# A change to a kernel

A Trainium2 kernel in raw Bass. Each change is traced through the code before it is run; then its result is given, and at the end why.

## The inputs

From the reference program:

~~~python
kernel_name = 'mk_decoder_postln_d4_seqx_r4_945b3a'
~~~

The reference program's inputs, by name, type and shape:

~~~text
x: float32 [16, 128, 256]
ctx_1024: float32 [16, 128, 256]
L0_attn_qkv_w: float32 [256, 768]
L0_attn_qkv_b: float32 [768]
L0_attn_out_w: float32 [256, 256]
L0_attn_out_b: float32 [256]
L0_attn_proj: float32 [16, 16, 64]
L0_xattn_Wq: float32 [256, 256]
L0_xattn_Wk: float32 [256, 256]
L0_xattn_Wv: float32 [256, 256]
L0_ffn_ln1_w: float32 [256]
L0_ffn_ln1_b: float32 [256]
L0_ffn_in_proj_w: float32 [768, 256]
L0_ffn_in_proj_b: float32 [768]
L0_ffn_out_proj_w: float32 [256, 256]
L0_ffn_out_proj_b: float32 [256]
L0_ffn_ln2_w: float32 [256]
L0_ffn_ln2_b: float32 [256]
L0_ffn_router_w: float32 [8, 256]
L0_ffn_w1: float32 [8, 256, 512]
L0_ffn_w2: float32 [8, 512, 256]
L1_attn_norm_w: float32 [256]
L1_attn_Wq: float32 [256, 256]
L1_attn_Wk: float32 [256, 128]
L1_attn_Wv: float32 [256, 128]
L1_attn_Wo: float32 [256, 256]
L1_attn_gate: float32 []
L1_attn_log_temperature: float32 []
L1_xattn_w: float32 [1, 1, 256]
L1_xattn_u: float32 [1, 1, 256]
L1_ffn_wr: float32 [256]
L1_ffn_br: float32 []
L1_ffn_W1: float32 [8, 256, 1024]
L1_ffn_b1: float32 [8, 1024]
L1_ffn_W2: float32 [8, 1024, 256]
L1_ffn_b2: float32 [8, 256]
L2_attn_qkv_w: float32 [256, 768]
L2_attn_c1: float32 []
L2_attn_c2: float32 []
L2_attn_conv1_w: float32 [4, 1, 3]
L2_attn_gn_g: float32 [4]
L2_attn_gn_b: float32 [4]
L2_attn_conv2_w: float32 [1, 4, 3]
L2_attn_conv2_b: float32 [1]
L2_attn_ch_w1: float32 [256, 64]
L2_attn_ch_b1: float32 [64]
L2_attn_ch_w2: float32 [64, 256]
L2_attn_ch_b2: float32 [256]
L2_attn_proj_w: float32 [256, 256]
L2_attn_proj_b: float32 [256]
L2_xattn_Wq: float32 [256, 256]
L2_xattn_bq: float32 [256]
L2_xattn_Wk: float32 [256, 256]
L2_xattn_bk: float32 [256]
L2_xattn_Wv: float32 [256, 256]
L2_xattn_bv: float32 [256]
L2_xattn_Wo: float32 [256, 256]
L2_xattn_bo: float32 [256]
L2_ffn_router_w: float32 [8, 256]
L2_ffn_router_bias: float32 [8]
L2_ffn_sw1: float32 [256, 512]
L2_ffn_sw3: float32 [256, 512]
L2_ffn_sw2: float32 [512, 256]
L2_ffn_ew1: float32 [8, 256, 256]
L2_ffn_ew2: float32 [8, 256, 256]
L3_attn_in_proj_w: float32 [1024, 256]
L3_attn_conv_w: float32 [512, 1, 4]
L3_attn_conv_b: float32 [512]
L3_attn_x_proj_w: float32 [544, 512]
L3_attn_dt_proj_w: float32 [512, 512]
L3_attn_dt_proj_b: float32 [512]
L3_attn_A_log: float32 [512, 16]
L3_attn_D: float32 [512]
L3_attn_out_proj_w: float32 [256, 512]
L3_ffn_k0: bool [512, 1024]
L3_ffn_k1: bool [1024, 1024]
L3_ffn_k2: bool [1024, 256]
L3_ffn_s0: float32 []
L3_ffn_s1: float32 []
L3_ffn_s2: float32 []
~~~

## The kernel

This version passes the check below. Parts that the changes do not touch are left out, as marked.

~~~python
from contextlib import ExitStack
import concourse.bass as bass
from concourse import mybir
F32 = mybir.dt.float32
BF16 = mybir.dt.bfloat16
F32R = mybir.dt.float32r
I32 = mybir.dt.int32
U8 = mybir.dt.uint8
ALU = mybir.AluOpType
ACT = mybir.ActivationFunctionType
AX_X = mybir.AxisListType.X
P = 128
NB = 4
# ... lines 14 to 68 left out
        self.before = sb("earlier_expert", [P, EXPERTS * EXPERTS])
# ... lines 70 to 107 left out
def tiles(ap, k):
    return ap.rearrange("p (k n) -> p k n", k=k)
def seq(b):
    return slice(b * P, (b + 1) * P)
# ... lines 112 to 191 left out
class Norms:
# ... lines 193 to 198 left out
    def root(self, chain, g):
        nc, of = self.net.nc, slice(NB * g, NB * (g + 1))
# ... lines 201 to 407 left out
def of_group(g):
    return slice(NB * g, NB * (g + 1))
# ... lines 410 to 427 left out
    kind, of = (("x", g - 2), ("c", g - 1), ("y", g - 1), ("", -1))[b]
# ... lines 429 to 550 left out
def l0_attn(net, prefetch):
    nc = net.nc
    w = net.weights("l0_attn")
    wqk, wv, wo = tiles(w["wqk"], FT), tiles(w["wv"], FT), tiles(w["wo"], FT)
    proj = tiles(w["proj"], 8)
# ... lines 556 to 558 left out
    def pair_cols(i):
        return slice((i % 2) * W, (i % 2 + 1) * W)
# ... lines 561 to 564 left out
        of = (("x", (k - 8) // 2), ("y", (k - 4) // 2)) if k % 2 == 0 else (("v", k // 2 + 1), ("c", (k - 3) // 2))
# ... lines 566 to 569 left out
    with ExitStack() as sub:
# ... lines 571 to 577 left out
        slots_sb = [tiles(net.r[:, 2 * i:2 * i + 2, :].rearrange("p b d -> p (b d)"), 4) for i in range(2)]
# ... lines 579 to 589 left out
        with nc.Block() as block:
# ... lines 591 to 600 left out
            def _(pe):
# ... lines 602 to 644 left out
                def score(k):
                    src, at = prime[k // 2 % 2], seq(k % 2)
                    for u in range(2):
                        for i in range(4):
                            for j in range(2):
                                of = slice(64 * j, 64 * j + 64)
# ... lines 651 to 815 left out
def l0_xattn(net, prefetch):
    nc = net.nc
    w = net.weights("l0_xattn")
    wq, wk, wv = (tiles(w[n], FT) for n in ("wq", "wk", "wv"))
# ... lines 820 to 904 left out
def l0_ffn_attention(net, prefetch):
    nc = net.nc
    w = net.weights("l0_ffn_attention")
    wq, wk, wv, wo = (tiles(w[n], FT) for n in ("wq", "wk", "wv", "wo"))
    with ExitStack() as sub:
# ... lines 910 to 912 left out
        router = tiles(net.weights("l0_ffn_experts")["router"], FT)
        net.weights("l0_ffn_attention")
        route = net.routing
# ... lines 916 to 929 left out
        before, after = Norms(net, sb, "h", h_root), Norms(net, sb, "x", rstd_ready)
        cT = tiles(net.r[:].rearrange("p b d -> p (b d)"), FT)
        normed = net.normed_all
        last = NB * (GROUPS - 1)
        with nc.Block() as block:
# ... lines 935 to 940 left out
            def _(pe):
# ... lines 942 to 946 left out
                def work(out, kind, g, i):
                    xT = net.xT_all[:, g, :, :]
                    if kind in "hx":
                        pe.wait_ge(h_ready if kind == "h" else x_ready, NB * (g + 1))
                        return turn(out, normed[:, NB * g:NB * (g + 1), :], g, i)
# ... lines 952 to 968 left out
                    if kind == "count":
                        return route.count_pe(pe, out, of_group(g))
# ... lines 971 to 997 left out
            def _(dve):
                chain = Chain(dve, dve_steps)
                def take(src, kind, g, i):
# ... lines 1001 to 1005 left out
                    if kind == "y":
                        x1 = normed[:, NB * g + 2 * i:NB * g + 2 * i + 2, :]
# ... lines 1008 to 1015 left out
                    if kind == "count":
                        return route.take_dve(src, of_group(g))
# ... lines 1018 to 1020 left out
                def shift(g):
                    heads.wait_taken(dve, heads.number["keys", g, 0])
                    chain(nc.vector.reduce_max(mx[:, of_group(g)], prob[:], AX_X))
                    nc.vector.tensor_tensor(prob[:], prob[:], mx[:, of_group(g)].unsqueeze(2).broadcast_to(
                        [P, NB, EXPERTS]), ALU.subtract).then_inc(shifted_ready, 1)
                def choose(g):
                    of, tt = of_group(g), nc.vector.tensor_tensor
                    dve.wait_ge(weighed, g + 1)
                    chain(nc.vector.reduce_sum(total[:, of], prob[:], AX_X))
                    chain(nc.vector.reciprocal(total[:, of], total[:, of]))
                    chain(tt(prob[:], prob[:], total[:, of].unsqueeze(2).broadcast_to([P, NB, EXPERTS]), ALU.mult))
                    ranks_dve(net, chain, prob[:], greater[:], equal[:])
                def mark(g):
                    of, tt = of_group(g), nc.vector.tensor_tensor
                    mark_dve(net, chain, chosen[:], greater[:], equal[:], ranks[:])
                    chain(tt(route.gates[:, of, :], prob[:], chosen[:], ALU.mult))
                    chain(nc.vector.tensor_copy(route.mask[:, of, :], chosen[:]))
                    route.sofar_dve(chain, of)
                def place(g):
                    heads.wait_taken(dve, heads.number["count", g, 0])
                    route.slots_dve(chain, of_group(g))
                    if g == GROUPS - 1:
                        route.table_dve(chain)
                        nc.vector.engine_nop().then_inc(table_ready, 1)
                def first_norm(g):
                    dve.wait_ge(net.x_back[0][g], 16 * NB)
                    for n in range(NB * g, NB * (g + 1)):
                        before.take(chain, n, net.x_all[:, n, :])
                    before.root(chain, g)
                def rest(k):
                    g, b = divmod(k, NB)
                    if b == 0 and g + 2 < GROUPS:
                        first_norm(g + 2)
                    for of in routed_in(k, "shift"):
                        shift(of)
                    if b == 2 and 1 <= g <= GROUPS:
                        dve.wait_ge(heads.taken_dve, heads.dve_upto[heads.number["y", g - 1, 1]])
                        nc.vector.engine_nop().then_inc(x1_ready, 1)
                        for n in range(NB * (g - 1), NB * g):
                            after.take(chain, n, normed[:, n, :])
                        after.root(chain, g - 1)
                    if b == 2 and g == GROUPS:
                        dve.wait_ge(base_ready, GROUPS)
                        dve.wait_ge(x_ready, last)
                        for n in range(last, SEQUENCES):
                            after.normalise(nc.vector, dve.wait_ge, n, normed[:, n, :], normed[:, n, :], x_ready)
                    for kind, do in (("place", place), ("choose", choose), ("mark", mark),
                                     ("weigh", lambda of: route.weights_dve(chain, of_group(of)))):
                        for of in routed_in(k, kind):
                            do(of)
                route.clear_dve(chain)
                dve.wait_ge(net.ready["l0_ffn_attention"], 16)
                for g in range(2):
                    first_norm(g)
                    for n in range(NB * g, NB * (g + 1)):
                        before.normalise(nc.vector, dve.wait_ge, n, normed[:, n, :], net.x_all[:, n, :], h_ready)
                heads.run_dve(dve, chain, take, rest)
            @block.gpsimd
            def _(pool):
                tt = nc.gpsimd.tensor_tensor
                def with_bias(g):
                    heads.wait_taken(pool, heads.number["h", g, 1])
                    pool.wait_ge(net.x_back[0][g], 16 * NB)
                    of = slice(NB * g, NB * (g + 1))
                    tt(normed[:, of, :], net.x_all[:, of, :], w["bo"].unsqueeze(1).broadcast_to([P, NB, D]),
                       ALU.add).then_inc(xb_ready, 1)
                def base(g):
                    pool.wait_ge(x1_ready, g + 1)
                    of = slice(NB * g, NB * (g + 1))
                    tt(net.x_all[:, of, :], net.x_all[:, of, :], normed[:, of, :], ALU.add).then_inc(base_ready, 1)
                heads.run_pool()
                pool.wait_ge(net.ready["l0_ffn_attention"], 16)
                with_bias(0)
                with_bias(1)
                for n in range(2 * NB, 3 * NB):
                    before.normalise(nc.gpsimd, pool.wait_ge, n, normed[:, n, :], net.x_all[:, n, :], h_ready)
                with_bias(2)
                for n in range(last, SEQUENCES):
                    before.normalise(nc.gpsimd, pool.wait_ge, n, normed[:, n, :], net.x_all[:, n, :], h_ready)
                for g in range(2, GROUPS):
                    base(g - 2)
                    pool.wait_ge(base_ready, g - 1)
                    for n in range(NB * (g - 2), NB * (g - 1)):
                        after.normalise(nc.gpsimd, pool.wait_ge, n, normed[:, n, :], normed[:, n, :], x_ready)
                    if g == 2:
                        with_bias(GROUPS - 1)
                route.scatter_pool(pool, normed, of_group(0))
                base(GROUPS - 2)
# ... lines 1109 to 1116 stand in the diff
    net.end_sublayer()
def ranks_dve(net, chain, key, greater, equal):
    nc, n = net.nc, key.shape[1]
    shape = [P, n, EXPERTS, EXPERTS]
    other = key.unsqueeze(2).broadcast_to(shape)
    own = key.unsqueeze(3).broadcast_to(shape)
    chain.step(nc.vector.tensor_tensor(greater, other, own, ALU.is_gt))
    chain(nc.vector.tensor_tensor(equal, other, own, ALU.is_equal))
    chain(nc.vector.tensor_tensor(equal.rearrange("p b e o -> p b (e o)"),
                                  equal.rearrange("p b e o -> p b (e o)"),
                                  net.before[:].unsqueeze(1).broadcast_to([P, n, EXPERTS * EXPERTS]),
                                  ALU.mult))
def mark_dve(net, chain, chosen, greater, equal, rank):
    nc = net.nc
    chain(nc.vector.tensor_tensor(greater, greater, equal, ALU.add))
    chain(nc.vector.reduce_sum(rank, greater, AX_X))
    chain(nc.vector.tensor_scalar(chosen, rank, 2.0, None, ALU.is_lt))
def floor_dve(nc, chain, out, src, whole, above):
    chain(nc.vector.tensor_copy(whole, src))
    chain(nc.vector.tensor_tensor(above, whole, src, ALU.is_gt))
    chain(nc.vector.tensor_tensor(out, whole, above, ALU.subtract))
class Routing:
    def __init__(self, net, sb, name, top_k):
        self.net, self.top_k, self.cols = net, top_k, EXPERT_COLS[name]
        self.tiles, self.tile = TILE_COUNTS[name], TILE_ROWS[name]
        wide = [P, SEQUENCES, EXPERTS]
        self.mask = sb("chosen_mask", wide, BF16)
        self.sofar = sb("chosen_so_far", [P, GROUPS + 1, EXPERTS], BF16)
        self.of_round = sb("chosen_in_round", [P, EXPERTS])
        self.rank, self.gates, self.picked = (sb(n, wide) for n in ("slots", "gates", "picked"))
        self.slot = [sb(f"slot{k}", [P, SEQUENCES]) for k in range(top_k)]
        self.slot_no = [sb(f"slot_number{k}", [P, SEQUENCES], I32) for k in range(top_k)]
        self.weight = [sb(f"slot_gate{k}", [P, SEQUENCES]) for k in range(top_k)]
        self.counts, self.need, self.upto, self.part = (sb(n, [P, EXPERTS]) for n in (
            "counts", "tiles_needed", "tiles_up_to", "part"))
        self.whole = sb("whole_tiles", [P, EXPERTS], I32)
        table_room = net.ctx_room[1][:].rearrange("p b d -> p (b d)")[:, NB * D - 320:].bitcast(BF16)
        self.past = [table_room[:, i * 320:i * 320 + self.tiles * EXPERTS].rearrange("p (t e) -> p t e", t=self.tiles)
                     for i in range(2)]
        self.expert, self.first, self.row = (sb(n, [P, self.tiles]) for n in ("tile_expert", "tile_first", "tile_row"))
        self.table = sb("tile_table", [P, 2, self.tiles], I32)
        self.scattered = net.scattered
        self.rows_moved = net.rows_moved
        net.rows_moved += top_k
    def begin(self, signals):
        self.mask_ready, self.slots_ready = signals
        self.rounds = {}
    def round(self, of):
        return self.rounds.setdefault((of.start, of.stop), len(self.rounds) + 1)
    def clear_dve(self, chain):
        chain(self.net.nc.vector.memset(self.sofar[:, 0, :], 0.0))
    def sofar_dve(self, chain, of):
        nc, r = self.net.nc, self.round(of)
        nc.vector.engine_nop().then_inc(self.mask_ready, 1)
        if of.stop < SEQUENCES:
            chain(nc.vector.reduce_sum(self.of_round[:], self.mask[:, of, :].rearrange("p b e -> p e b"), AX_X))
            chain(nc.vector.tensor_tensor(self.sofar[:, r, :], self.sofar[:, r - 1, :], self.of_round[:], ALU.add))
    def count_pe(self, pe, bank, of):
        pe.wait_ge(self.mask_ready, self.round(of))
        m, ones, r = of.stop - of.start, self.net.ones[:], self.round(of)
        end = m + (of.stop == SEQUENCES)
        def from_tile(ap, first):
            return (bank[:, first * EXPERTS:end * EXPERTS].rearrange("p (b e) -> p b e", e=EXPERTS),
                    ap.unsqueeze(1).broadcast_to([P, end - first, EXPERTS]))
        out, before = from_tile(self.sofar[:, r - 1, :], 0)
        pe.matmul(out, ones, before, start=True, stop=False)
        for n in range(end - 1):
            out, chosen = from_tile(self.mask[:, of.start + n, :], n + 1)
            pe.matmul(out, ones, chosen, start=False, stop=False)
        return pe.matmul(bank[:, 0:m * EXPERTS], self.net.earlier[:],
                         self.mask[:, of, :].rearrange("p b e -> p (b e)"), start=False, stop=True)
    def take_dve(self, bank, of):
        nc, m = self.net.nc, of.stop - of.start
        ins = nc.vector.tensor_tensor(self.rank[:, of, :],
                                      bank[:, 0:m * EXPERTS].rearrange("p (b e) -> p b e", b=m),
                                      self.net.slot0[:].unsqueeze(1).broadcast_to([P, m, EXPERTS]), ALU.add)
        if of.stop == SEQUENCES:
            ins = nc.vector.tensor_copy(self.counts[:], bank[:, m * EXPERTS:(m + 1) * EXPERTS])
        return ins
    def slots_dve(self, chain, of):
        nc, m = self.net.nc, of.stop - of.start
        tt = nc.vector.tensor_tensor
        rank, mask, gates = self.rank[:, of, :], self.mask[:, of, :], self.gates[:, of, :]
        chain(tt(rank, rank, mask, ALU.mult))
        if self.top_k == 1:
            chain(nc.vector.reduce_sum(self.slot[0][:, of], rank, AX_X))
            nc.vector.tensor_copy(self.slot_no[0][:, of], self.slot[0][:, of]).then_inc(self.slots_ready, 1)
            return
        low, high = (self.slot[k][:, of] for k in range(2))
        chain(nc.vector.reduce_max(high, rank, AX_X))
        chain(nc.vector.tensor_copy(self.slot_no[1][:, of], high))
        chain(nc.vector.reduce_sum(low, rank, AX_X))
        chain(tt(low, low, high, ALU.subtract))
        nc.vector.tensor_copy(self.slot_no[0][:, of], low).then_inc(self.slots_ready, 1)
    def weights_dve(self, chain, of):
        nc, m = self.net.nc, of.stop - of.start
        tt = nc.vector.tensor_tensor
        rank, mask, gates, picked = (a[:, of, :] for a in (self.rank, self.mask, self.gates, self.picked))
        for k in range(2):
            chain(tt(picked, rank, self.slot[k][:, of].unsqueeze(2).broadcast_to([P, m, EXPERTS]), ALU.is_equal))
            chain(tt(picked, picked, mask, ALU.mult))
            chain(tt(picked, picked, gates, ALU.mult))
            chain(nc.vector.reduce_sum(self.weight[k][:, of], picked, AX_X))
    def table_dve(self, chain):
        net, nc = self.net, self.net.nc
        tt, ts = nc.vector.tensor_tensor, nc.vector.tensor_scalar
        need, upto, part = self.need[:], self.upto[:], self.part[:]
        chain(ts(upto, self.counts[:], 1.0 / self.tile, (self.tile - 1.0) / self.tile, ALU.mult, ALU.add))
        floor_dve(nc, chain, need, upto, self.whole[:], part)
        chain(nc.vector.tensor_copy(upto, need))
        for k in (1, 2, 4):
            chain(nc.vector.tensor_copy(part, upto))
            chain(tt(upto[:, k:], part[:, k:], part[:, 0:EXPERTS - k], ALU.add))
        shape = [P, self.tiles, EXPERTS]
        number = net.tile_no[:, 0:self.tiles]
        chain(tt(self.past[0], number.unsqueeze(2).broadcast_to(shape), upto.unsqueeze(1).broadcast_to(shape),
                 ALU.is_ge))
        chain(nc.vector.reduce_sum(self.expert[:], self.past[0], AX_X))
        chain(tt(self.past[1], self.past[0], need.unsqueeze(1).broadcast_to(shape), ALU.mult))
        chain(nc.vector.reduce_sum(self.first[:], self.past[1], AX_X))
        chain(tt(self.first[:], number, self.first[:], ALU.subtract))
        chain(ts(self.first[:], self.first[:], float(self.tile), None, ALU.mult))
        chain(ts(self.row[:], self.expert[:], float(ROWS), None, ALU.mult))
        chain(tt(self.row[:], self.row[:], self.first[:], ALU.add))
# ... lines 1241 to 1252 stand in the diff
                    source[:, n, :], None).then_inc(self.scattered, 16)
def first_weights(net, name):
    room = net.xT_all[:].rearrange("p g f t -> p (g f t)")
    if name == "l0_ffn_experts":
        return [(room[:, 2048 * t:2048 * (t + 1)], None) for t in range(2)], 32
    if name == "l1_ffn":
        return [(room[:, 0:4096], net.ctx_room[0][:].rearrange("p b d -> p (b d)")[:, 0:8 + D])], 64
    return [], 0
def load_first_weights(sp, net, name):
    params, table, cols = net.params[name + "_experts"], net.routing.table, EXPERT_COLS[name]
    for t, (both, biases) in enumerate(first_weights(net, name)[0]):
        n = both.shape[1]
        at = sp.value_load(table[0:1, 1, t:t + 1], min_val=0, max_val=(EXPERTS - 1) * cols)
        sp.dma_start(both, params[:, bass.ds(at, n)]).then_inc(net.first_weights, 16)
        if biases is not None:
            sp.dma_start(biases, params[:, n:][:, bass.ds(at, cols - n)]).then_inc(net.first_weights, 16)
class Sparse:
    XT, HIDDEN, OUT = (0, 1), (2, 3, 4, 7), (5, 6)
    def __init__(self, net, sub, name, signals, routing, n_hidden, func, rooms, scale=None, bias=False):
        top_k = routing.top_k
        self.net, self.name, self.top_k, self.n, self.func = net, name, top_k, n_hidden, func
        self.rooms, self.x_rooms, self.scale, self.bias = rooms, min(rooms, 4) if TILE_ROWS[name] > P else rooms, scale, bias
        self.tiles, self.tile = TILE_COUNTS[name], TILE_ROWS[name]
        self.first, self.first_ready = first_weights(net, name)
        self.blocks, self.per_bank = self.tile // P, min(512 // self.tile, n_hidden)
        (self.xT_in_psum, self.xT_ready, self.hidden_in_psum, self.hidden_ready, self.out_in_psum,
         self.out_ready) = signals[4:10]
        self.y_rooms = 2 if self.blocks > 1 else 4
        at = 10 + self.y_rooms
        self.stored, self.x_loaded = signals[10:at], signals[at:at + self.x_rooms]
        self.w_loaded = signals[at + self.x_rooms:at + self.x_rooms + rooms]
        assert len(self.w_loaded) == rooms
        self.scattered, self.gathered = net.scattered, net.gathered
        self.rows_moved = routing.rows_moved
        self.cols = EXPERT_COLS[name]
        self.slot_no, self.weight, self.table = routing.slot_no, routing.weight, routing.table
        sb = net.scratch(sub)
        self.xt = [sb(f"tile_x{i}", [P, self.blocks, D]) for i in range(self.x_rooms)]
        room = sb("tile_weights", [P, rooms * self.cols])
        self.w = [room[:, i * self.cols:(i + 1) * self.cols] for i in range(rooms)]
        self.xT = [sb(f"tile_xT{i}", [P, FT, self.tile]) for i in range(2)]
        self.hidden = [sb(f"hidden{i}", [P, n_hidden, self.tile]) for i in range(2)]
        self.y = [net.r[:, i:i + 1, :] if self.blocks == 1 else sb(f"tile_y{i}", [P, self.blocks, D])
                  for i in range(self.y_rooms)]
    def weights_of(self, t):
        if t < len(self.first):
            return self.first[t]
        room, both = self.w[self.room_of(t)], 2 * self.n * D
        return room[:, 0:both], room[:, both:]
    def room_of(self, t):
        return (t - len(self.first)) % self.rooms
    def w1(self, t):
        return tiles(self.weights_of(t)[0][:, 0:self.n * D], FT)
    def w2(self, t):
        return tiles(self.weights_of(t)[0][:, self.n * D:2 * self.n * D], self.n)
    def b1(self, t, m):
        return self.weights_of(t)[1][:, m:m + 1]
    def b2(self, t):
        return self.weights_of(t)[1][:, self.n:self.n + D]
    def tile_rows(self, row):
        return self.net.slots_dram[bass.ds(row, self.tile), :].rearrange("(j p) d -> p j d", p=P)
    def run_sp(self, sp, at_tile={}):
        net = self.net
        row = {}
        def load_x(t):
            if t >= self.x_rooms:
                sp.wait_ge(self.xT_in_psum, t - self.x_rooms + 1)
            row[t] = sp.value_load(self.table[0:1, 0, t:t + 1], min_val=0,
                                   max_val=EXPERTS * ROWS + (self.tiles - 1) * self.tile)
            sp.dma_start(self.xt[t % self.x_rooms][:], self.tile_rows(row[t])).then_inc(
                self.x_loaded[t % self.x_rooms], 16)
        def load_w(t):
            if t < len(self.first):
                return
            if t >= len(self.first) + self.rooms:
                sp.wait_ge(self.out_in_psum, t - self.rooms + 1)
                if self.bias:
                    sp.wait_ge(self.out_ready, t - self.rooms + 1)
            at = sp.value_load(self.table[0:1, 1, t:t + 1], min_val=0, max_val=(EXPERTS - 1) * self.cols)
            sp.dma_start(self.w[self.room_of(t)],
# ... lines 1333 to 1341 left out
        for t in range(self.tiles):
            if t + early < self.tiles:
# ... lines 1344 to 1350 left out
    def wait_stored(self, engine):
        for i in range(self.y_rooms):
            engine.wait_ge(self.stored[i], 16 * ((self.tiles - 1 - i) // self.y_rooms + 1))
    def run_pe(self, pe):
# ... lines 1355 to 1391 left out
        for t in range(self.tiles):
            if t + 1 < self.tiles:
                hidden(t + 1)
            if t + 2 < self.tiles:
                turn(t + 2)
            out(t)
    def run_act(self, act):
        net, units, per = self.net, self.n // self.per_bank, self.per_bank
        for t in range(self.tiles):
# ... lines 1401 to 1414 left out
    def run_dve(self, dve):
# ... lines 1416 to 1429 left out
        for t in range(self.tiles):
            if t + 2 < self.tiles:
# ... lines 1432 to 1517 left out
        homes, route = Homes(net), net.routing
# ... lines 1519 to 1545 left out
class Turns:
    LN2, LN1, NEW, RMS = slice(0, 4), slice(4, 8), slice(8, 12), slice(12, 16)
# ... lines 1548 to 1561 left out
        of = ((self.LN2, i - 2), (self.LN1, i - 1), (self.NEW, i + 2), (self.RMS, i + 2))
# ... lines 1563 to 1565 left out
    def roots(self, chain, i):
# ... lines 1567 to 1575 left out
        of = slice(measured[0].start, measured[-1].stop)
        chain(ts(self.var[:, r, of], var[:, of], EPS, None, ALU.add))
        new, rms, every = self.NEW, self.RMS, slice(members[0].start, members[-1].stop)
# ... lines 1579 to 1593 left out
def l1_attn(net, prefetch):
    nc = net.nc
    w = net.weights("l1_attn")
    wq, wkv, wo = (tiles(w[n], FT) for n in ("wq", "wkv", "wo"))
    with ExitStack() as sub:
# ... lines 1599 to 1622 left out
        route = net.routing
# ... lines 1624 to 1626 left out
        ROUNDS, COUNT = [of_group(g) for g in range(GROUPS)], 7
# ... lines 1628 to 1633 left out
        with nc.Block() as block:
# ... lines 1635 to 1645 left out
            def _(pe):
# ... lines 1647 to 1676 left out
                def four(u, lhs_tile, rhs_tile, mask, done, shift):
# ... lines 1678 to 1688 left out
                    for a in range(4):
                        b, i = 2 * u + a // 2, a % 2
                        for j in range(2):
                            rows = slice(HD * j, HD * (j + 1))
# ... lines 1693 to 1858 left out
            def _(dve):
# ... lines 1860 to 1917 left out
                def second(g):
                    dve.wait_ge(gate_ready, g + 1)
                    dve.wait_ge(wkv_in_psum, g + 1)
                    for i in range(2):
                        of = slice(2 * i, 2 * i + 2)
# ... lines 1923 to 1994 left out
            def _(pool):
# ... lines 1996 to 2001 left out
                for of in ROUNDS:
                    pool.wait_ge(x2_ready, of.stop)
                    route.scatter_pool(pool, net.x_all, of)
# ... lines 2005 to 2026 left out
def l2_attn(net, prefetch):
    nc = net.nc
    w = net.weights("l2_attn")
    wqk, wv, wo, ch_w1 = (tiles(w[n], FT) for n in ("wqk", "wv", "wo", "ch_w1"))
    c1, c2, conv2_b = w["c1"], w["c2"], w["conv2_b"]
    ROWS = slice(0, CT_)
    with ExitStack() as sub:
# ... lines 2034 to 2065 left out
        with nc.Block() as block:
# ... lines 2067 to 2153 left out
            def _(act):
                def arrive(g):
                    of = slice(NB * g, NB * (g + 1))
# ... lines 2157 to 2216 left out
            def _(dve):
                chain = Chain(dve, dve_steps)
                tt, ts, stt = nc.vector.tensor_tensor, nc.vector.tensor_scalar, nc.vector.scalar_tensor_tensor
                def arrive(g):
                    of = slice(NB * g, NB * (g + 1))
# ... lines 2222 to 2338 left out
def l2_xattn(net, prefetch):
    nc = net.nc
    router = tiles(net.weights("l2_ffn")["router"], FT)
    w = net.weights("l2_xattn")
    wq, wk, wv, wo = (tiles(w[n], FT) for n in ("wq", "wk", "wv", "wo"))
    with ExitStack() as sub:
# ... lines 2345 to 2352 left out
        cT = tiles(net.r[:].rearrange("p b d -> p (b d)"), FT)
# ... lines 2354 to 2448 left out
def l2_ffn(net, prefetch):
    nc = net.nc
    w = net.weights("l2_ffn")
    router, sw1, sw3, sw2 = tiles(w["router"], FT), tiles(w["sw1"], FT), tiles(w["sw3"], FT), tiles(w["sw2"], 4)
    with ExitStack() as sub:
# ... lines 2454 to 2457 left out
        route = Routing(net, sb, "l2_ffn", 2)
# ... lines 2459 to 2461 left out
        gates, every = route.gates, slice(0, SEQUENCES)
# ... lines 2463 to 2466 left out
        base = tiles(net.xT_all[:].rearrange("p g f t -> p (g f t)"), SEQUENCES)
# ... lines 2468 to 2475 left out
        with nc.Block() as block:
# ... lines 2477 to 2593 left out
            def _(pool):
                route.scatter_pool(pool, net.x_all, every)
# ... lines 2596 to 2622 left out
class StepWeights:
    BANKS = (2, 3, 6, 7)
    def __init__(self, net, signals):
# ... lines 2626 to 2631 left out
        self.rank, self.dt = tiles(w["w_rank"], DT_), tiles(w["w_dt"], DT_)
# ... lines 2633 to 2655 left out
def l3_attn(net, prefetch):
    nc = net.nc
    w = net.weights("l3_attn")
    w_in, w_bc, w_out = tiles(w["w_in"], FT), tiles(w["w_bc"], DT_), tiles(w["w_out"], DT_)
    w_step = tiles(w["w_rank"], DT_)
    taps = w["w_dt"].rearrange("p (m k n) -> p m k n", m=DT_, k=TAPS)
    total = GROUPS * UNITS
    with ExitStack() as sub:
# ... lines 2664 to 2679 left out
        x_in = tiles(spare[:, 0:DT_ * T], DT_)
# ... lines 2681 to 2689 left out
        base = tiles(net.xT_all[:].rearrange("p g f t -> p (g f t)"), SEQUENCES)
# ... lines 2691 to 2711 left out
        with nc.Block() as block:
# ... lines 2713 to 3001 left out
            def _(dve):
# ... lines 3003 to 3051 left out
                def first_steps():
                    of = slice(0, 2)
# ... lines 3054 to 3180 left out
def l3_xattn(net, prefetch):
    nc = net.nc
    net.stage = "l3_xattn"
    with ExitStack() as sub:
# ... lines 3185 to 3193 left out
        with nc.Block() as block:
# ... lines 3195 to 3241 left out
            def _(act):
# ... lines 3243 to 3248 left out
                def root(g):
                    of = slice(NB * g, NB * (g + 1))
# ... lines 3251 to 3267 left out
            def _(dve):
# ... lines 3269 to 3272 left out
                for g in range(GROUPS):
                    of = slice(NB * g, NB * (g + 1))
# ... lines 3275 to 3306 left out
def l3_ffn(net, prefetch):
    nc = net.nc
    w = net.weights("l3_ffn")
    with ExitStack() as sub:
# ... lines 3311 to 3320 left out
        k0, k1, k2 = tiles(bits[:, 0:4096], 4), tiles(bits[:, 4096:4096 + 8192], 8), tiles(bits[:, 4096 + 8192:BITS], 8)
# ... lines 3322 to 3478 left out
def decoder(nc, x, ctx, out, params, cols, consts):
    with ExitStack() as cx:
# ... lines 3481 to 3634 left out
        with ExitStack() as early:
# ... lines 3636 to 3644 left out
            with ExitStack() as first:
                net.normed_all = first.enter_context(nc.sbuf_tensor("normed", [P, SEQUENCES, D], F32))
# ... lines 3647 to 3798 left out
        "before": np.tile(np.tril(np.ones((EXPERTS, EXPERTS), np.float32), -1).reshape(1, -1), (P, 1)),
# ... lines 3800 to 3809 left out
~~~

## The check

Each version is built for the chip and then run in the instruction-level simulator with its race detector on. The run must end, and the outputs must be finite and agree with the reference within bounds. A version can fail by a data race, a semaphore race, a deadlock, NaN or inf, wrong values, a read of memory that it has not written, or a refusal by the build. The simulator fills memory that was never written with NaN and refuses most reads of bytes that still belong to an earlier tile. The race detector takes semaphore waits and drains, with what follows from them, as order. Queue order serves between TensorE's matmuls and transposes, except in the row-tile case below; on another engine it does not order a compute instruction's write after an earlier compute instruction's read, whatever the distance. It also counts as data races, when nothing orders them, two engines on one PSUM bank and 32-partition quadrant, reads included; two matmuls from different row tiles of one tiling mode into one bank and quadrant; and two Pool instructions in which different Q7 cores both read or both write the same 16 partitions, the cores being counted from each operand's start partition. A wait on an engine's compute instruction covers its earlier compute instructions. Most reads of SBUF or PSUM bytes last written under another tensor's name are refused, padding included.

## Change 1, to the kernel above

~~~diff
--- before.py
+++ after.py
@@ -1109,8 +1109,9 @@
                 pool.wait_ge(base_ready, GROUPS - 1)
                 for n in range(NB * (GROUPS - 2), last):
                     after.normalise(nc.gpsimd, pool.wait_ge, n, normed[:, n, :], normed[:, n, :], x_ready)
-                route.scatter_pool(pool, normed, of_group(1))
+                route.scatter_pool(pool, normed, of_group(1), slice(NB, NB + 1))
                 base(GROUPS - 1)
+                route.scatter_pool(pool, normed, of_group(1), slice(NB + 1, 2 * NB))
                 pool.wait_ge(x_ready, SEQUENCES)
                 for g in range(2, GROUPS):
                     route.scatter_pool(pool, normed, of_group(g))
@@ -1241,12 +1242,13 @@
         chain(nc.vector.tensor_copy(self.table[:, 0, :], self.row[:]))
         chain(ts(self.expert[:], self.expert[:], EXPERTS - 1.0, float(self.cols), ALU.min, ALU.mult))
         chain(nc.vector.tensor_copy(self.table[:, 1, :], self.expert[:]))
-    def scatter_pool(self, pool, source, of):
+    def scatter_pool(self, pool, source, of, tiles=None):
         net, nc = self.net, self.net.nc
         if self.round(of) == 1:
             pool.wait_ge(net.slots_zeroed, 16 * (EXPERTS + 1))
         pool.wait_ge(self.slots_ready, self.round(of))
-        for n in range(of.start, of.stop):
+        tiles = tiles or of
+        for n in range(tiles.start, tiles.stop):
             for k in range(self.top_k):
                 nc.gpsimd.indirect_dma_start(
                     net.slots_dram, bass.IndirectOffsetOnAxis(ap=self.slot_no[k][:, n:n + 1], axis=0),
~~~

### Trace

1. Hunk one, `l0_ffn_attention` Pool body: the single `scatter_pool(pool, normed, of_group(1))` becomes two calls, one over `slice(NB, NB + 1)` before `base(GROUPS - 1)` and one over `slice(NB + 1, 2 * NB)` after it. It touches `normed`, `slot_no`, `slots_dram`, `slots_ready`, `scattered`, and the place of `base_ready`'s last increment. Hunk two: `scatter_pool` gains `tiles=None`, sets `tiles = tiles or of`, and loops over it.

2. Does the new parameter break the method by hiding the module function `tiles`? The body calls no `tiles(...)`; it uses only `net`, `nc`, `self.round(of)` and the loop. A slice object is always true in Python, so `tiles or of` gives the passed slice, and `of` for `None`. Other callers (`of_group(0)`, `of_group(g)`, `ROUNDS`, `every`) keep their ranges.

3. Coverage with `NB = 4`: the first call gives n = 4; the second gives n = 5, 6, 7. Together that is 4..7, each tile once. With `top_k` DMAs per tile, group 1 still posts `4 * top_k` increments of 16 to `scattered`. Operands keep their shape: `slot_no[k][:, n:n + 1]` and `source[:, n, :]`, still issued from GpSimd, where the Trainium skill places indirect DMA.

4. Could the partial slice enter a new round into `self.rounds`? Both calls use `self.round(of)` with `of` = slice(4, 8), key (4, 8). In the Block's order PE comes before DVE and Pool, and `count_pe` registers the groups; either way the key is the existing one. Round 1 belongs to group 0, so the `slots_zeroed` wait does not move, and group 0's scatter is earlier on Pool. Both calls emit `slots_ready >= round(4, 8)`; the second is already met, as nothing printed lowers the semaphore.

5. Who writes `normed[:, 4:8]` before the late reads? With four groups (`with_bias(0..2)` and `GROUPS - 1` form the set), the loop's g = 3 trip normalises tiles 4..7 on Pool. The DMA is asynchronous, so Pool's own issue order would not be enough. Next come `base(2)`, incrementing `base_ready` to 3, and `pool.wait_ge(base_ready, GROUPS - 1)`. A wait on that instruction covers the earlier compute instructions on Pool, including all of tiles 4..7. It precedes both scatter calls.

6. Does `base(3)` collide with scatters in flight? Its text writes `net.x_all[:, 12:16]` and reads `normed[:, 12:16]`; tile 4's DMAs read `normed[:, 4]` and `slot_no` column 4 and write `slots_dram`. No byte is shared. The reverse, tiles 5..7 issued with `base(3)` running, is disjoint too. DVE's following normalise writes `normed[:, 12:16]`, where `for n in range(last, SEQUENCES)` starts at 12, also clear of 5..7.

7. `slot_no` column sources: `slots_dve` writes `slot_no[1]` before the chained reduce and subtract, then `slot_no[0]` with the increment of `slots_ready`. The wait covers both. Later `place(2)` and `place(3)` write columns 8..15 only.

8. Could the order now deadlock? `base(3)` waits `x1_ready >= 4`, which DVE gives at b == 2, g == 4. Tiles 5..7 now wait for this. Does DVE need them first? The printed DVE waits are on `heads`, `weighed`, `x_back`, `base_ready`, `x_ready`; none is on `scattered`. DVE's `base_ready >= 4` is met by `base(3)`, which sits behind the same `slots_ready` wait as before and fewer DMAs. So no new edge from Pool to DVE runs through the delayed scatters. Waits by the other engines in omitted lines are unseen, though the deferred DMAs signal only `scattered`.

9. Semaphore ordering: the increments of `base_ready`, `x1_ready` and `x_ready` keep their sequence on each engine. `pool.wait_ge(x_ready, SEQUENCES)` still precedes scatters of groups 2 and 3, and it still follows tiles 5..7, which do not need it. `scattered` receives the same total in the same DMA order; only a Pool add stands between.

10. Do the scatters' destinations conflict? The Trainium skill warns that indices repeated within one indirect DMA lose data; each DMA still takes one tile's column with unchanged slots, and the row assignment across DMAs is not altered by timing.

11. Weighed: the riskiest access is the late read of `normed[:, 5:8]` after `base(3)`; `pool.wait_ge(base_ready, GROUPS - 1)` closes it, and the disjoint slices close the overlap. No fault shows on any schedule, so the forecast is a pass.

Verdict before the run: it passes the check (chance of passing: 93 in 100).

### Result

The version passed the check.

## Why change 1 passed

A near version deadlocked:

~~~text
DeadlockException: Deadlock detected!
simulate(): machine quiescent with 15 timeline(s) still parked — deadlock:
  Core 0: ACT is stuck at I-5895 (Activation, kernel.py:990): signal10 (Sem110) is 63 and must be >= 64. PL I-22082 (TensorTensor, kernel.py:3091) would add 1, but comes 415 instructions after I-6790, where PL is stuck; 153 more instructions would add to it.
  Core 0: DVE is stuck at I-6528 (EventSemaphore, just before kernel.py:210): signal18 (Sem118) is 3 and must be >= 4. PL I-6796 (TensorTensor, kernel.py:1090) would add 1, but comes 4 instructions after I-6790, where PL is stuck; 294 more instructions would add to it.
[cut]
~~~

From that version to this one:

~~~diff
--- before.py
+++ after.py
@@ -1110,7 +1110,7 @@
                 for n in range(NB * (GROUPS - 2), last):
                     after.normalise(nc.gpsimd, pool.wait_ge, n, normed[:, n, :], normed[:, n, :], x_ready)
-                route.scatter_pool(pool, normed, slice(NB, NB + 1))
+                route.scatter_pool(pool, normed, of_group(1), slice(NB, NB + 1))
                 base(GROUPS - 1)
-                route.scatter_pool(pool, normed, slice(NB + 1, 2 * NB))
+                route.scatter_pool(pool, normed, of_group(1), slice(NB + 1, 2 * NB))
                 pool.wait_ge(x_ready, SEQUENCES)
                 for g in range(2, GROUPS):
@@ -1243,10 +1243,11 @@
         chain(ts(self.expert[:], self.expert[:], EXPERTS - 1.0, float(self.cols), ALU.min, ALU.mult))
         chain(nc.vector.tensor_copy(self.table[:, 1, :], self.expert[:]))
-    def scatter_pool(self, pool, source, of):
+    def scatter_pool(self, pool, source, of, tiles=None):
         net, nc = self.net, self.net.nc
         if self.round(of) == 1:
             pool.wait_ge(net.slots_zeroed, 16 * (EXPERTS + 1))
         pool.wait_ge(self.slots_ready, self.round(of))
-        for n in range(of.start, of.stop):
+        tiles = tiles or of
+        for n in range(tiles.start, tiles.stop):
             for k in range(self.top_k):
                 nc.gpsimd.indirect_dma_start(
~~~

The place most easily broken is the round number. `round` runs `self.rounds.setdefault((of.start, of.stop), len(self.rounds) + 1)`, so an unfamiliar slice gets a new number instead of its group's. The printed code decides this.

`count_pe`, traced earlier in the Block, registers the four groups as rounds 1 to 4, and `slots_dve` increments `slots_ready` once per group, four times in all. This version passes `of_group(1)` as `of`, so both waits ask for round 2; the new `tiles` argument only narrows the loop, first to tile 4, then to 5..7.

The near version passed `slice(NB, NB + 1)` as `of`. Key (4, 5) is new, so its wait asked for 5, which four increments never reach. The message shows PL stuck at I-6790, likely that wait. I-6796, the TensorTensor that would raise `signal18` from 3 to 4, stands behind it; that fits `base(GROUPS - 1)` and DVE's `dve.wait_ge(base_ready, GROUPS)`. The entry naming PL's own wait is cut.

Splitting the DMAs is itself sound: tiles 4..7 are normalised on Pool before `base(2)`, whose third increment `pool.wait_ge(base_ready, GROUPS - 1)` awaits, and `base(3)` touches only sequences 12..15.

On a chip. No chip run of this version is shown, and a pass in the simulator leaves that open.

The trace in hindsight. The forecast was right. Step 4 decided it, by asking whether a partial slice enters a new round and closing that with the unchanged key (4, 8); step 5 closes the late read of `normed`.

Step 8 is false in its list "The printed DVE waits are on `heads`, `weighed`, `x_back`, `base_ready`, `x_ready`": `dve.wait_ge(net.ready["l0_ffn_attention"], 16)` is printed too. Its conclusion stands.

Step 9 is false in "only a Pool add stands between": the `x1_ready` wait in `base(3)` and the second call's `slots_ready` wait also stand there.

Step 8 left open the waits of other engines in omitted lines; the pass settles that no deadlock arises in the simulator.

To carry over. When a call that waits by a number looked up from its slice is split into parts, check that each part still looks up the original key, since a new key here demands a count that no engine signals.
